# A change to a kernel

A Trainium2 kernel in Tile for eight cores. Each change is traced through the code before it is run; then its result is given, and at the end why.

## The inputs

From the reference program:

~~~python
kernel_name = 'mk_seq_postln_d1_jaxref_r4_ab91af'
_drawn_inputs = setup_float32
def setup_float32(seed: int=0):
    np.random.seed(seed)
    _w = jnp.asarray
    def _L0_attn_setup():
        import jax, jax.numpy as jnp
        import numpy as np
        H, HKV, HD = (16, 4, 128)
        def _rope(x, cos, sin):
            xr = x.reshape(*x.shape[:-1], HD // 2, 2)
            a, b = (xr[..., 0], xr[..., 1])
            c = cos[None, :, None, :]
            s = sin[None, :, None, :]
            return jnp.stack([a * c - b * s, a * s + b * c], axis=-1).reshape(x.shape)
        key = jax.random.key(0)
        ks = jax.random.split(key, 5)
        B, T, C = (2, 512, 512)
        std = 0.02
        return {'x': jax.random.normal(ks[0], (B, T, C), jnp.float32), 'Wq': jax.random.normal(ks[1], (C, H * HD), jnp.float32) * std, 'bq': jnp.zeros((H * HD,), jnp.float32), 'Wk': jax.random.normal(ks[2], (C, HKV * HD), jnp.float32) * std, 'bk': jnp.zeros((HKV * HD,), jnp.float32), 'Wv': jax.random.normal(ks[3], (C, HKV * HD), jnp.float32) * std, 'bv': jnp.zeros((HKV * HD,), jnp.float32), 'Wo': jax.random.normal(ks[4], (H * HD, C), jnp.float32) * std, 'bo': jnp.zeros((C,), jnp.float32)}
    _L0_attn_in = _L0_attn_setup()
    def _L0_ffn_setup():
        import jax, jax.numpy as jnp
        import numpy as np
        TOP_K = 8
        CAPACITY = 256
        key = jax.random.key(0)
        k1, k2, k3, k4 = jax.random.split(key, 4)
        B, S, H, E, I = (2, 256, 512, 64, 192)
        hidden_states = jax.random.normal(k1, (B, S, H), dtype=jnp.float32)
        router_weight = jax.random.normal(k2, (E, H), dtype=jnp.float32) * 0.02
        gate_up_proj = jax.random.normal(k3, (E, H, 2 * I), dtype=jnp.float32) * 0.02
        down_proj = jax.random.normal(k4, (E, I, H), dtype=jnp.float32) * 0.02
        return {'hidden_states': hidden_states, 'router_weight': router_weight, 'gate_up_proj': gate_up_proj, 'down_proj': down_proj}
    _L0_ffn_in = _L0_ffn_setup()
    _d = {'L0_attn_x': _L0_attn_in['x'], 'L0_attn_Wq': _L0_attn_in['Wq'], 'L0_attn_bq': _L0_attn_in['bq'], 'L0_attn_Wk': _L0_attn_in['Wk'], 'L0_attn_bk': _L0_attn_in['bk'], 'L0_attn_Wv': _L0_attn_in['Wv'], 'L0_attn_bv': _L0_attn_in['bv'], 'L0_attn_Wo': _L0_attn_in['Wo'], 'L0_attn_bo': _L0_attn_in['bo'], 'L0_ffn_router_weight': _L0_ffn_in['router_weight'], 'L0_ffn_gate_up_proj': _L0_ffn_in['gate_up_proj'], 'L0_ffn_down_proj': _L0_ffn_in['down_proj']}
    _x0 = _d['L0_attn_x']
    _d['L0_attn_x'] = jax.random.normal(jax.random.fold_in(jax.random.key(0), 1), (1, 2048, 512), dtype=_x0.dtype)
    del _x0
    return _d
def setup_float32(seed=0):
    import zlib
    import numpy as np
    out = dict(_drawn_inputs(seed))
    spreads = {'L0_attn_bq': (0.0, 0.8),
     'L0_attn_bk': (0.0, 0.8),
     'L0_attn_bv': (0.0, 0.1),
     'L0_attn_bo': (0.0, 0.1)}
    factors = {'L0_attn_Wq': 3.572,
     'L0_attn_Wk': 3.514,
     'L0_ffn_router_weight': 5.471,
     'L0_ffn_gate_up_proj': 4.936,
     'L0_ffn_down_proj': 4.934}
    for name, (base, spread) in spreads.items():
        noise = np.random.default_rng([zlib.crc32(name.encode()), seed]).standard_normal(out[name].shape)
        drawn = base * np.exp(spread * noise) if base else spread * noise
        out[name] = jnp.asarray(drawn.astype(out[name].dtype))
    for name, factor in factors.items():
        out[name] = (out[name] * factor).astype(out[name].dtype)
    return out
def setup_inputs():
    return {k: jnp.asarray(v).astype(jnp.bfloat16) for k, v in setup_float32(0).items()}
~~~

## The kernel

This version passes the check below.

~~~python
import contextlib
import ml_dtypes
import numpy as np
import concourse.bass as bass
from concourse import mybir
BF = mybir.dt.bfloat16
F32 = mybir.dt.float32
I32 = mybir.dt.int32
U32 = mybir.dt.uint32
FR = mybir.dt.float32r
KM = 64.0
A = mybir.ActivationFunctionType
O = mybir.AluOpType
X = mybir.AxisListType.X
G8 = [list(range(8))]
T, C, NB = 2048, 512, 16
def input_shard_spec():
    return {
        "L0_attn_Wk": (None, ("core_a", "core_b")),
        "L0_attn_bk": (("core_a", "core_b"),),
        "L0_attn_Wv": (None, ("core_a", "core_b")),
        "L0_attn_bv": (("core_a", "core_b"),),
        "L0_attn_Wq": (None, "hbm"),
        "L0_attn_bq": ("hbm",),
        "L0_ffn_gate_up_proj": (("core_a", "core_b", "hbm"), None, None),
        "L0_ffn_down_proj": (("core_a", "core_b", "hbm"), None, None),
    }
CONST = {}
def _consts():
    bf = ml_dtypes.bfloat16
    p = np.arange(128)
    cols = {}
    cols["ident"] = np.eye(128)
    cols["ustrict"] = (p[:, None] < p[None, :]).astype(float)
    cols["ones"] = np.ones((128, 128))
    cols["iota1"] = np.tile(np.arange(16.0)[None], (128, 1))
    cols["iota2"] = np.tile(np.arange(16.0)[None] + 1, (128, 1))
    cols["diag"] = (p[:, None] // 16 == np.arange(8)[None]).astype(float)
    cols["delta"] = (p[:, None] % 16 == np.arange(16)[None]).astype(float)
    b = np.arange(16)
    cols["bidx"] = np.tile(1.0 + b[None].astype(float), (128, 1))
    cols["diagx"] = np.tile(np.repeat(cols["diag"], 16, 1), (1, 3))
    cols["neg"] = np.where(p[:, None] > p[None, :], -1e30, 0.0)
    off, out = {}, []
    pos = 0
    for k, v in cols.items():
        off[k] = (pos, v.shape[1])
        out.append(v)
        pos += v.shape[1]
    packed = np.concatenate(out, 1).astype(bf)
    pf = np.zeros((128, 2), np.float32)
    pf[:, 0] = p
    pf[:, 1] = 2048 + p
    d = np.arange(128)
    theta = (1.0 / 10000.0 ** (np.arange(0, 128, 2, dtype=np.float32) / np.float32(128))).astype(np.float32)
    fr = (np.arange(T, dtype=np.float32)[:, None] * theta[None, :]).astype(np.float32)
    cos = np.cos(fr.astype(np.float64)).T[d // 2]
    sin = np.sin(fr.astype(np.float64)).T[d // 2] * np.where(d % 2 == 0, -1.0, 1.0)[:, None]
    tab = np.stack([cos, sin], 1).astype(np.float32)
    tab = tab.reshape(128, 2, 4, 512).transpose(2, 0, 1, 3)
    return off, packed, pf, tab
def kernel(tc, ins, outs):
    nc = tc.nc
    off, packed, pf, tab = _consts()
    c_packed = nc.inline_tensor(packed, name="c_packed")
    c_pf = nc.inline_tensor(pf, name="c_pf")
    c_tab = nc.inline_tensor(np.ascontiguousarray(tab.reshape(4 * 128, 1024)), name="c_tab")
    c_idf = nc.inline_tensor(np.eye(128, dtype=np.float32), name="c_idf")
    x_d = ins["L0_attn_x"][0]
    out_d = outs[0][0]
    pid = nc.partition_id()
    x1_d = nc.dram_tensor("x1_d", [T, C], BF)
    y_d = nc.dram_tensor("y_d", [T + 128, C], BF)
    with tc.sbuf_pool(name="cst", bufs=1) as cst, tc.sbuf_pool(name="wk", bufs=2) as wk:
        def T1(shape, dt, name, tag=None):
            return cst.tile(shape, dt, name=name, tag=tag or name)
        cp = T1([128, packed.shape[1]], BF, "cp")
        nc.scalar.dma_start(out=cp[:], in_=c_packed[:, :])
        x_sb = T1([128, NB, C], BF, "x_sb", tag="big0")
        xv = x_d.rearrange("(b p) c -> p b c", p=128)
        tab_sb = T1([128, 4, 2, 512], F32, "tab_sb", tag="big1")
        def cc(k):
            return cp[:, off[k][0]:off[k][0] + off[k][1]]
        ident = cc("ident")
        j = pid // 2
        wq = T1([128, 4, 2, 128], BF, "wq")
        wqv = ins["L0_attn_Wq"].rearrange("(a p) n -> p a n", p=128)
        wk_sb = T1([128, 4, 128], BF, "wk_sb")
        wv_sb = T1([128, 4, 128], BF, "wv_sb")
        bqk = T1([128, 3], BF, "bqk")
        bv = T1([128, 128], BF, "bv")
        idf = T1([128, 128], F32, "idf")
        bo = T1([128, C], BF, "bo")
        pfs = T1([128, 2], F32, "pfs")
        rw = T1([64, C], BF, "rw")
        xo = T1([128, 2, C], BF, "xo")
        zt = T1([128, C], BF, "zt")
        def load_x(i):
            nc.sync.dma_start(out=x_sb[:, 4 * i:4 * i + 4, :], in_=xv[:, 4 * i:4 * i + 4, :])
        def load_tab(i):
            nc.sync.dma_start(out=tab_sb[:, i], in_=c_tab[128 * i:128 * i + 128, :].rearrange("p (s t) -> p s t", s=2))
        load_x(0)
        nc.scalar.dma_start(out=wk_sb[:], in_=ins["L0_attn_Wk"].rearrange("(a p) n -> p a n", p=128))
        with nc.allow_non_contiguous_dma(reason="bias columns"):
            nc.scalar.dma_start(out=bqk[:, 2:3], in_=ins["L0_attn_bk"][:].rearrange("(p o) -> p o", o=1))
            for i in range(2):
                nc.scalar.dma_start(out=bqk[:, i:i + 1], in_=ins["L0_attn_bq"][bass.ds(j * 128 + 512 * i, 128)].rearrange("(p o) -> p o", o=1))
        load_tab(0)
        for i in range(2):
            nc.scalar.dma_start(out=wq[:, :, i, :], in_=wqv[:, :, bass.ds(j * 128 + 512 * i, 128)])
        nc.scalar.dma_start(out=wv_sb[:], in_=ins["L0_attn_Wv"].rearrange("(a p) n -> p a n", p=128))
        bqkf = T1([128, 3], F32, "bqkf")
        nc.vector.tensor_copy(bqkf[:, 0:2], bqk[:, 0:2])
        nc.vector.tensor_scalar(bqkf[:, 2:3], bqk[:, 2:3], KM, None, op0=O.mult)
        nc.scalar.dma_start(out=bv[:], in_=ins["L0_attn_bv"][:].rearrange("(o n) -> o n", o=1).to_broadcast([128, 128]))
        nc.scalar.dma_start(out=idf[:], in_=c_idf[:, :])
        nc.gpsimd.memset(zt[:], 0.0)
        zd = y_d[:, :].rearrange("(a p) c -> p a c", p=128)
        for i in range(1, 4):
            load_x(i)
            load_tab(i)
        wo = T1([128, 16, C], FR, "wo")
        wov = ins["L0_attn_Wo"].rearrange("(h p) n -> p h n", p=128)
        for h in range(0, 16, 4):
            nc.gpsimd.dma_start(out=wo[:, h:h + 4, :], in_=wov[:, h:h + 4, :])
        nc.sync.dma_start(out=bo[:], in_=ins["L0_attn_bo"][:].rearrange("(o n) -> o n", o=1).to_broadcast([128, C]))
        nc.sync.dma_start(out=pfs[:], in_=c_pf[:, :])
        nc.sync.dma_start(out=rw[:], in_=ins["L0_ffn_router_weight"][:, :])
        for c in range(2):
            nc.sync.dma_start(out=xo[:, c, :], in_=x_d[bass.ds(pid * 128 + 1024 * c, 128), :])
        nc.sync.dma_start(out=zd, in_=zt[:].unsqueeze(1).to_broadcast([128, 17, C]))
        es = contextlib.ExitStack()
        at = es.enter_context(tc.sbuf_pool(name="at", bufs=2))
        xT = T1([128, 4, T], BF, "xT", tag="big2")
        kk = T1([128, 2, T], FR, "kk")
        vr = T1([128, NB, 128], FR, "vr")
        ones32 = T1([128, 128], F32, "ones32")
        nc.vector.memset(ones32[:], 1.0)
        onesr = T1([128, 128], FR, "onesr")
        nc.vector.tensor_copy(onesr[:], ones32[:])
        mone = T1([128, 1], F32, "mone")
        nc.gpsimd.memset(mone[:], -1.0)
        osend = {}
        D = T1([128, 2, 3, 16], F32, "D")
        wrT = T1([128, 4, 64], FR, "wrT")
        xb = T1([128, 2, C], F32, "xb")
        x1 = T1([128, 2, C], F32, "x1")
        x1b = T1([128, 2, C], BF, "x1b")
        msend = T1([128, 2, 8, 2, 8], BF, "msend")
        mrecv = T1([128, 2, 8, 16], BF, "mrecv")
        mhalf = T1([128, 1], F32, "mhalf")
        nc.vector.memset(mhalf[:], -0.5)
        SWAP = [i ^ 1 for i in range(32)]
        with tc.psum_pool(name="psS", bufs=2) as psS, tc.psum_pool(name="psV", bufs=2) as psV, tc.psum_pool(name="psM", bufs=2) as psM:
            def transpose_x(g):
                ps = psM.tile([128, 4, 256], BF, name="mi")
                for bb in range(2):
                    for a in range(4):
                        nc.tensor.transpose(ps[:, a, bb * 128:bb * 128 + 128], x_sb[:, 2 * g + bb, a * 128:a * 128 + 128], ident)
                if g % 2 == 0:
                    nc.vector.tensor_copy(xT[:, :, g * 256:g * 256 + 256], ps[:])
                else:
                    nc.scalar.copy(xT[:, :, g * 256:g * 256 + 256], ps[:])
            def proj(n, s):
                ps = psM.tile([128, 512], F32, name="mi")
                for a in range(4):
                    w = wq[:, a, s, :] if s < 2 else wk_sb[:, a, :]
                    nc.tensor.matmul(ps[:], lhsT=w, rhs=xT[:, a, n * 512:n * 512 + 512], start=(a == 0), stop=(a == 3))
                raw = at.tile([128, 512], F32, name="raw")
                nc.scalar.activation(raw[:], ps[:], A.Identity, bias=bqkf[:, s:s + 1], scale=1.0 if s < 2 else KM)
                sw = at.tile([128, 512], F32, name="sw")
                nc.vector.stream_shuffle(sw[:].bitcast(U32), raw[:].bitcast(U32), SWAP)
                nc.gpsimd.tensor_tensor(out=raw[:], in0=raw[:], in1=tab_sb[:, n, 0], op=O.mult)
                nc.vector.tensor_tensor(out=sw[:], in0=sw[:], in1=tab_sb[:, n, 1], op=O.mult)
                nc.vector.tensor_tensor(out=raw[:], in0=raw[:], in1=sw[:], op=O.add)
                if s < 2:
                    aa = at.tile([128, 2, 512], FR, name="aa", bufs=3)
                    nc.scalar.activation(aa[:, 0], raw[:], A.Copy, scale=1.0 - 1.0 / KM)
                    nc.vector.tensor_tensor(out=aa[:, 1], in0=raw[:], in1=aa[:, 0], op=O.subtract)
                    return aa
                b1 = kk[:, 0, n * 512:n * 512 + 512]
                nc.scalar.activation(b1, raw[:], A.Copy, scale=1.0 / KM)
                nc.vector.scalar_tensor_tensor(kk[:, 1, n * 512:n * 512 + 512], b1, -(KM - 1.0), raw[:], op0=O.mult, op1=O.add)
            def projv(n):
                ps = psM.tile([128, 4, 128], F32, name="mi")
                for t in range(4):
                    for a in range(4):
                        nc.tensor.matmul(ps[:, t, :], lhsT=xT[:, a, n * 512 + t * 128:n * 512 + t * 128 + 128], rhs=wv_sb[:, a, :], start=(a == 0), stop=(a == 3))
                nc.vector.tensor_tensor(out=vr[:, 4 * n:4 * n + 4, :], in0=ps[:], in1=bv[:].unsqueeze(1).to_broadcast([128, 4, 128]), op=O.add)
            def attn(n, i, aa, fillers):
                if (n // 2, i) not in osend:
                    osend[n // 2, i] = T1([128, 8, 128], FR, f"osend{n // 2}{i}", tag=f"osend{i}")
                os = osend[n // 2, i]
                pv = psV.tile([128, 512], F32, name="pv")
                acc = at.tile([128, 2, 512], F32, name="acc", tag="acc", bufs=2)
                accr = at.tile([128, 2, 512], FR, name="accr", bufs=1)
                nc.gpsimd.memset(acc[:, 1, 0:128], 0.0)
                ng = 2 * n + 2
                groups = [(4 * n, 4 * n + 1), (4 * n + 2, 4 * n + 3)] + [(2 * g, 2 * g + 1) for g in range(2 * n)]
                def scores(g):
                    s = psS.tile([128, 2, 512], F32, name="s")
                    p = at.tile([128, 2, 512], FR, name="p", bufs=3)
                    for jj, kc in enumerate(groups[g]):
                        lo = max(0, kc - 4 * n) * 128
                        for u in range(2):
                            nc.tensor.matmul(s[:, jj, lo:512], lhsT=kk[:, u, kc * 128:kc * 128 + 128], rhs=aa[:, u, lo:512], start=(u == 0), stop=(u == 1 and kc < 4 * n), skip_group_check=True)
                        if kc >= 4 * n:
                            nc.tensor.matmul(s[:, jj, lo:lo + 128], lhsT=ident, rhs=cc("neg"), start=False, stop=True, skip_group_check=True)
                    if g >= 2:
                        nc.scalar.activation(p[:], s[:], A.Exp, scale=0.25)
                    else:
                        for jj, kc in enumerate(groups[g]):
                            lo = (kc - 4 * n) * 128
                            nc.scalar.activation(p[:, jj, lo:512], s[:, jj, lo:512], A.Exp, scale=0.25)
                    return p
                def pvmm(g, p):
                    for jj, kc in enumerate(groups[g]):
                        lo = max(0, kc - 4 * n) * 128
                        nc.tensor.matmul(pv[:, lo:512], lhsT=vr[:, kc, :], rhs=p[:, jj, lo:512], start=(g == 0 and jj == 0), stop=(g == ng - 1 and jj == 1), skip_group_check=True)
                    last = accr if g == ng - 1 else acc
                    if g == 0:
                        nc.vector.tensor_copy(acc[:, 0, :], p[:, 0, :])
                        nc.vector.tensor_copy(acc[:, 1, 128:512], p[:, 1, 128:512])
                    elif g == 1:
                        nc.vector.tensor_tensor(out=acc[:, 0, 256:512], in0=acc[:, 0, 256:512], in1=p[:, 0, 256:512], op=O.add)
                        nc.vector.tensor_tensor(out=acc[:, 1, 384:512], in0=acc[:, 1, 384:512], in1=p[:, 1, 384:512], op=O.add)
                        if last is accr:
                            nc.vector.tensor_copy(accr[:], acc[:])
                    else:
                        nc.vector.tensor_tensor(out=last[:], in0=acc[:], in1=p[:], op=O.add)
                ps_ = [scores(0), scores(1)]
                for g in range(2, ng):
                    ps_.append(scores(g))
                    pvmm(g - 2, ps_[g - 2])
                    if fillers:
                        fillers.pop(0)()
                for g in range(ng - 2, ng):
                    pvmm(g, ps_[g])
                    if fillers and n == 0:
                        fillers.pop(0)()
                while fillers:
                    fillers.pop(0)()
                def fin1():
                    lp = psM.tile([128, 4, 2], F32, name="mi")
                    for t in range(4):
                        for jj in range(2):
                            nc.tensor.matmul(lp[:, t, :], lhsT=accr[:, jj, t * 128:t * 128 + 128], rhs=onesr[:, 0:2], start=(jj == 0), stop=(jj == 1))
                    rl = at.tile([128, 4], F32, name="rl")
                    nc.vector.reciprocal(rl[:].unsqueeze(2), lp[:, :, 0:1])
                    rr = at.tile([128, 4], FR, name="rr")
                    nc.vector.tensor_copy(rr[:], rl[:])
                    nc.vector.tensor_tensor(out=rl[:], in0=rl[:], in1=rr[:], op=O.subtract)
                    rd = at.tile([128, 2, 4, 128], FR, name="rd", tag="acc", bufs=2)
                    idb = idf[:].unsqueeze(1).to_broadcast([128, 4, 128])
                    nc.gpsimd.tensor_tensor(out=rd[:, 1], in0=idb, in1=rl[:].unsqueeze(2).to_broadcast([128, 4, 128]), op=O.mult)
                    nc.vector.tensor_tensor(out=rd[:, 0], in0=idb, in1=rr[:].unsqueeze(2).to_broadcast([128, 4, 128]), op=O.mult)
                    st["rd"] = rd
                def fin2():
                    rd = st.pop("rd")
                    lb = psM.tile([128, 512], F32, name="mi")
                    for u in range(2):
                        nc.tensor.matmul(lb[:], lhsT=onesr[:], rhs=rd[:, u].rearrange("p t q -> p (t q)"), start=(u == 0), stop=(u == 1))
                    ls = at.tile([128, 512], F32, name="ls", tag="raw")
                    nc.scalar.copy(ls[:], lb[:])
                    nc.vector.tensor_tensor(out=os[:, (4 * n) % 8:(4 * n) % 8 + 4, :], in0=pv[:].rearrange("p (t q) -> p t q", t=4), in1=ls[:].rearrange("p (t q) -> p t q", t=4), op=O.mult)
                return [fin1, fin2]
            def setup_misc():
                ps = psM.tile([128, 4, 64], BF, name="mi")
                for a in range(4):
                    nc.tensor.transpose(ps[:, a, :], rw[:, a * 128:a * 128 + 128], ident[0:64, 0:64])
                nc.vector.tensor_copy(wrT[:], ps[:])
                nc.gpsimd.tensor_tensor(out=xb[:], in0=xo[:], in1=bo[:].unsqueeze(1).to_broadcast([128, 2, C]), op=O.add)
            def layernorm(dst, src):
                st = wk.tile([128, 6], F32, name="bst")
                nc.vector.bn_stats(st[:], src)
                mv = wk.tile([128, 2], F32, name="bmv")
                nc.vector.bn_aggr(mv[:], st[:])
                rs = wk.tile([128, 1], F32, name="brs")
                nc.vector.tensor_scalar(mv[:, 1:2], mv[:, 1:2], 1e-5, None, op0=O.add)
                nc.gpsimd.tensor_tensor(out=rs[:], in0=mv[:, 1:2], in1=mhalf[:], op=O.pow)
                nc.vector.tensor_scalar(dst, src, mv[:, 0:1], rs[:], op0=O.subtract, op1=O.mult)
            def exch(c, i):
                orv = T1([128, 8, 128], FR, f"orecv{c}{i}", tag=f"orecv{i}")
                with tc.collective(replica_groups=G8, shared_outs=[orv[:]], sems=1) as col:
                    inc = col.remote_dma_broadcast_einops(orv[:], osend[c, i][:], remote_sem=col.sems[0], rearrange="R p S f -> S p R f")
                    col.wait_inc(col.sems[0], inc, acquire=[orv[:]])
                osend[c, i, "r"] = orv
            def oproj(c, i):
                orv = osend[c, i, "r"]
                ps = psM.tile([128, 512], F32, name="mi")
                for r in range(8):
                    h = 8 * (r % 2) + 4 * i + r // 2
                    nc.tensor.matmul(ps[:], lhsT=orv[:, r, :], rhs=wo[:, h, :], start=(r == 0), stop=(r == 7))
                xp = xb[:, c, :]
                nc.vector.tensor_tensor(out=xp, in0=ps[:], in1=xb[:, c, :], op=O.add)
            def post(c):
                layernorm(x1[:, c, :], xb[:, c, :])
                nc.scalar.copy(x1b[:, c, :], x1[:, c, :])
                xdst = x1_d[c * 1024:(c + 1) * 1024, :]
                with tc.collective(replica_groups=G8, shared_outs=[mrecv[:, c], xdst], sems=2) as col:
                    inc1 = col.remote_dma_broadcast_einops(xdst, x1b[:, c, :], remote_sem=col.sems[1], repeat="R p f -> S (R p) f")
                    router(c)
                    inc0 = col.remote_dma_broadcast_einops(mrecv[:, c], msend[:, c].rearrange("p s k e -> p s (k e)"), remote_sem=col.sems[0], rearrange="R p S f -> S p R f")
                    col.wait_inc(col.sems[0], inc0, acquire=[mrecv[:, c]])
                    col.wait_inc(col.sems[1], inc1, acquire=[xdst])
            def router(c):
                ps = psM.tile([128, 4, 128], F32, name="mi")
                for a in range(4):
                    nc.tensor.transpose(ps[:, a, :], x1[:, c, a * 128:a * 128 + 128], idf[:])
                x1T = at.tile([128, 2, 4, 128], FR, name="x1T", tag="p", bufs=3)
                nc.scalar.copy(x1T[:, 0], ps[:])
                nc.vector.tensor_tensor(out=x1T[:, 1], in0=ps[:], in1=x1T[:, 0], op=O.subtract)
                psl = psM.tile([128, 64], F32, name="mi")
                for a in range(4):
                    for u in range(2):
                        nc.tensor.matmul(psl[:], lhsT=x1T[:, u, a, :], rhs=wrT[:, a, :], start=(a == 0 and u == 0), stop=(a == 3 and u == 1))
                lg = wk.tile([128, 64], F32, name="lg")
                nc.vector.tensor_copy(lg[:], psl[:])
                mx = wk.tile([128, 8], F32, name="mx")
                nc.vector.max(mx[:], lg[:])
                rep = wk.tile([128, 64], F32, name="rep")
                nc.vector.match_replace(rep[:], mx[:], lg[:], -3.0e38)
                msk = wk.tile([128, 64], F32, name="msk")
                nc.vector.tensor_tensor(out=msk[:], in0=rep[:], in1=lg[:], op=O.not_equal)
                nmx = wk.tile([128, 1], F32, name="nmx")
                nc.vector.tensor_scalar(nmx[:], mx[:, 0:1], -1.0, None, op0=O.mult)
                ex = wk.tile([128, 64], F32, name="ex")
                nc.scalar.activation(ex[:], lg[:], A.Exp, bias=nmx[:])
                sm = wk.tile([128, 1], F32, name="sm")
                wex = wk.tile([128, 64], F32, name="wex")
                nc.vector.scalar_tensor_tensor(wex[:], ex[:], 1.0, msk[:], op0=O.mult, op1=O.mult, accum_out=sm[:])
                rsm = wk.tile([128, 1], F32, name="rsm")
                nc.vector.reciprocal(rsm[:], sm[:])
                nc.vector.tensor_copy(msend[:, c, :, 0, :], msk[:].rearrange("p (s e) -> p s e", s=8))
                nc.vector.tensor_scalar(msend[:, c, :, 1, :], wex[:].rearrange("p (s e) -> p s e", s=8), rsm[:], None, op0=O.mult)
            def route(c):
                psP = psM.tile([128, 8, 8], F32, name="mi")
                def M(u, n):
                    return mrecv[:, u // 8, u % 8:u % 8 + n, 0:8]
                nc.tensor.matmul(psP[:], lhsT=cc("ustrict"), rhs=M(8 * c, 8), start=True, stop=False, skip_group_check=True)
                ops = []
                for d in range(1, 8 * c + 8):
                    lo = max(8 * c, d)
                    s0, s1 = lo - d, 8 * c + 8 - d
                    cuts = sorted({s0, s1} | ({8} if s0 < 8 < s1 else set()))
                    for u, v in zip(cuts[:-1], cuts[1:]):
                        ops.append((u + d - 8 * c, u, v - u))
                for q, (o0, u, n) in enumerate(ops):
                    nc.tensor.matmul(psP[:, o0:o0 + n, :], lhsT=cc("ones"), rhs=M(u, n), start=False, stop=(q == len(ops) - 1), skip_group_check=True)
                pi = wk.tile([128, 64], I32, name="pi")
                nc.vector.tensor_copy(pi[:], psP[:].rearrange("p b e -> p (b e)"))
                ii = wk.tile([128, 64], I32, name="ii")
                nc.vector.tensor_single_scalar(ii[:], pi[:], 15, O.bitwise_and)
                ji = wk.tile([128, 64], I32, name="ji")
                nc.vector.tensor_single_scalar(ji[:], pi[:], 4, O.arith_shift_right)
                ib = wk.tile([128, 64], BF, name="ib")
                nc.scalar.copy(ib[:], ii[:])
                jb = wk.tile([128, 64], BF, name="jb")
                nc.vector.scalar_tensor_tensor(jb[:].rearrange("p (b e) -> p b e", b=8), ji[:].rearrange("p (b e) -> p b e", b=8), 1.0, mrecv[:, c, :, 0:8], op0=O.add, op1=O.mult)
                R = wk.tile([128, 3, 64, 16], BF, name="R", bufs=1)
                occ = R[:, 2]
                nc.vector.tensor_tensor(out=occ, in0=jb[:].unsqueeze(2).to_broadcast([128, 64, 16]), in1=cc("iota2").unsqueeze(1).to_broadcast([128, 64, 16]), op=O.is_equal)
                ohi = wk.tile([128, 64, 16], BF, name="ohi", bufs=1)
                nc.vector.tensor_tensor(out=ohi[:], in0=ib[:].unsqueeze(2).to_broadcast([128, 64, 16]), in1=cc("iota1").unsqueeze(1).to_broadcast([128, 64, 16]), op=O.is_equal)
                nc.gpsimd.tensor_tensor(out=R[:, 1].rearrange("p (b e) j -> p b (e j)", b=8), in0=occ.rearrange("p (b e) j -> p b (e j)", b=8), in1=cc("bidx")[:, 8 * c:8 * c + 8].unsqueeze(2).to_broadcast([128, 8, 128]), op=O.mult)
                nc.vector.tensor_scalar(R[:, 0], occ, pfs[:, 0:1], None, op0=O.mult)
                nc.vector.tensor_tensor(out=occ.rearrange("p (b e) j -> p b e j", b=8), in0=occ.rearrange("p (b e) j -> p b e j", b=8), in1=mrecv[:, c, :, 8:16].unsqueeze(3).to_broadcast([128, 8, 8, 16]), op=O.mult)
                psD = psM.tile([128, 3, 128], F32, name="mi")
                for b in range(8):
                    nc.tensor.matmul(psD[:], lhsT=ohi[:, 8 * b:8 * b + 8, :].rearrange("p e i -> p (e i)"), rhs=R[:, :, 8 * b:8 * b + 8, :].rearrange("p q e j -> p q (e j)"), start=(b == 0), stop=(b == 7))
                Dm = wk.tile([128, 3, 8, 16], F32, name="Dm", bufs=1)
                nc.vector.tensor_tensor(out=Dm[:].rearrange("p q e j -> p (q e j)"), in0=psD[:].rearrange("p q n -> p (q n)"), in1=cc("diagx"), op=O.mult)
                nc.vector.tensor_reduce(out=D[:, c], in_=Dm[:].rearrange("p q e j -> p q j e"), axis=X, op=O.add)
            def load_experts():
                wl = {}
                wgu0 = T1([128, 4, 4, 384], BF, "wgu0", tag="kk")
                wgu1 = T1([128, 4, 4, 384], BF, "wgu1", tag="big1")
                wd = T1([128, 2, 8, C], BF, "wd", tag="big2")
                for e in range(8):
                    nc.sync.dma_start(out=(wgu0, wgu1)[e // 4][:, e % 4], in_=ins["L0_ffn_gate_up_proj"][e].rearrange("(a p) f -> p a f", p=128))
                nc.sync.dma_start(out=wd[:, 0], in_=ins["L0_ffn_down_proj"][:, 0:128, :].rearrange("e p f -> p e f"))
                nc.sync.dma_start(out=wd[0:64, 1], in_=ins["L0_ffn_down_proj"][:, 128:192, :].rearrange("e p f -> p e f"))
                return wgu0, wgu1, wd
            st = {}
            def prj(n, i):
                st[n, i] = proj(n, i)
            def trans(n):
                transpose_x(2 * n)
                transpose_x(2 * n + 1)
            trans(0)
            proj(0, 2)
            prj(0, 0)
            projv(0)
            prj(0, 1)
            fin = []
            for n in range(4):
                nxt = []
                if n < 3:
                    nxt = [lambda n=n: trans(n + 1), lambda n=n: proj(n + 1, 2), lambda n=n: projv(n + 1), lambda n=n: prj(n + 1, 0)]
                if n == 3:
                    nxt = [lambda: oproj(0, 0), lambda: oproj(0, 1), lambda: post(0)]
                fin = attn(n, 0, st[n, 0], fin + nxt)
                nxt = []
                if n < 3:
                    nxt = [lambda n=n: prj(n + 1, 1)]
                if n == 0:
                    nxt.append(setup_misc)
                if n == 2:
                    nxt = nxt + [lambda: exch(0, 0), lambda: exch(0, 1)]
                if n == 3:
                    nxt = [lambda: exch(1, 0), lambda: route(0), lambda: oproj(1, 0)]
                fin = attn(n, 1, st[n, 1], fin + nxt)
            for fn in fin:
                fn()
            wgu0, wgu1, wd = load_experts()
            exch(1, 1)
            oproj(1, 1)
            post(1)
            route(1)
            L = wk.tile([128, 48, 16], BF, name="L", bufs=1)
            Ds = wk.tile([128, 48], F32, name="Ds")
            nc.vector.tensor_tensor(out=Ds[:], in0=D[:, 0].rearrange("p q j -> p (q j)"), in1=D[:, 1].rearrange("p q j -> p (q j)"), op=O.add)
            nc.vector.tensor_tensor(out=L[:], in0=Ds[:].unsqueeze(2).to_broadcast([128, 48, 16]), in1=cc("delta").unsqueeze(1).to_broadcast([128, 48, 16]), op=O.mult)
            psI = psM.tile([128, 3, 2, 8], F32, name="mi")
            for q in (1, 0, 2):
                for jh in range(2):
                    nc.tensor.matmul(psI[:, q, jh, :], lhsT=L[:, q * 16 + jh * 8:q * 16 + jh * 8 + 8, :].rearrange("p j i -> p (j i)"), rhs=cc("diag"), start=True, stop=True)
            idxg = T1([128, 2, 8], I32, "idxg")
            idxs = T1([128, 2, 8], I32, "idxs")
            wS = T1([128, 2, 8], F32, "wS")
            I3 = wk.tile([128, 3, 16], F32, name="I3")
            nc.vector.tensor_copy(I3[:], psI[:].rearrange("p q h e -> p q (h e)"))
            b0 = wk.tile([128, 16], F32, name="b0")
            nc.vector.tensor_scalar(b0[:], I3[:, 1, :], 1.0, 0.0, op0=O.subtract, op1=O.max)
            tok = wk.tile([128, 16], F32, name="tok")
            nc.vector.scalar_tensor_tensor(tok[:], b0[:], 128.0, I3[:, 0, :], op0=O.mult, op1=O.add)
            nc.vector.tensor_copy(idxg[:].rearrange("p h e -> p (h e)"), tok[:])
            t2 = wk.tile([128, 16], F32, name="t2")
            nc.vector.tensor_scalar(t2[:], I3[:, 1, :], 0.5, pfs[:, 1:2], op0=O.is_lt, op1=O.mult)
            nc.vector.tensor_tensor(out=tok[:], in0=t2[:], in1=tok[:], op=O.add)
            nc.vector.tensor_copy(idxs[:].rearrange("p h e -> p (h e)"), tok[:])
            nc.vector.tensor_copy(wS[:].rearrange("p h e -> p (h e)"), I3[:, 2, :])
        es.close()
        ex = es.enter_context(tc.sbuf_pool(name="ex", bufs=2))
        with tc.psum_pool(name="psE", bufs=2) as psE:
            for e in range(8):
                xeT = ex.tile([128, 4, 256], BF, name="xeT")
                pst = psE.tile([128, 4, 256], BF, name="pst")
                for jh in range(2):
                    xg = ex.tile([128, C], BF, name="xg", bufs=4)
                    nc.gpsimd.indirect_dma_start(out=xg[:], out_offset=None, in_=x1_d[:, :], in_offset=bass.IndirectOffsetOnAxis(ap=idxg[:, jh, e:e + 1].bitcast(U32), axis=0))
                    for a in range(4):
                        nc.tensor.transpose(pst[:, a, jh * 128:jh * 128 + 128], xg[:, a * 128:a * 128 + 128], ident)
                nc.vector.tensor_copy(xeT[:], pst[:])
                pg0 = psE.tile([128, 2, 256], F32, name="pg0")
                pg1 = psE.tile([64, 2, 256], F32, name="pg1")
                for dst, f0, m in ((pg0[:, 0, :], 0, 128), (pg0[:, 1, :], 192, 128), (pg1[:, 0, :], 128, 64), (pg1[:, 1, :], 320, 64)):
                    for a in range(4):
                        nc.tensor.matmul(dst, lhsT=(wgu0, wgu1)[e // 4][:, e % 4, a, f0:f0 + m], rhs=xeT[:, a, :], start=(a == 0), stop=(a == 3))
                hs0 = ex.tile([128, 256], BF, name="hs0")
                hs1 = ex.tile([64, 256], BF, name="hs1")
                h0 = ex.tile([128, 256], BF, name="h0")
                h1 = ex.tile([64, 256], BF, name="h1")
                nc.scalar.activation(hs0[:], pg0[:, 0, :], A.Silu)
                nc.vector.tensor_tensor(out=h0[:], in0=pg0[:, 1, :], in1=hs0[:], op=O.mult)
                nc.scalar.activation(hs1[:], pg1[:, 0, :], A.Silu)
                nc.vector.tensor_tensor(out=h1[:], in0=pg1[:, 1, :], in1=hs1[:], op=O.mult)
                for jh in range(2):
                    py = psE.tile([128, C], F32, name="py")
                    nc.tensor.matmul(py[:], lhsT=h0[:, jh * 128:jh * 128 + 128], rhs=wd[:, 0, e, :], start=True, stop=False)
                    nc.tensor.matmul(py[:], lhsT=h1[:, jh * 128:jh * 128 + 128], rhs=wd[0:64, 1, e, :], start=False, stop=True)
                    ys = ex.tile([128, C], BF, name="ys", bufs=4)
                    nc.scalar.activation(ys[:], py[:], A.Copy, scale=wS[:, jh, e:e + 1])
                    sc = nc.gpsimd.indirect_dma_start(out=y_d[:, :], out_offset=bass.IndirectOffsetOnAxis(ap=idxs[:, jh, e:e + 1].bitcast(U32), axis=0), in_=ys[:], in_offset=None, compute_op=O.add)
                    if jh == 0:
                        sc0 = sc
                    else:
                        tc.declare_no_dep(sc.ins, sc0.ins, reason="slots of one expert hold different tokens; empty slots go to a trash row each")
        with tc.psum_pool(name="psF", bufs=2) as psF:
            yr = T1([128, 2, 8, C], BF, "yr", tag="big0")
            oall = T1([128, 2, 8, C], BF, "oall", tag="big2")
            with tc.collective(replica_groups=G8, shared_outs=[yr[:]], sems=2) as col:
                for c in range(2):
                    inc = col.remote_dma_broadcast_einops(yr[:, c], y_d[c * 1024:(c + 1) * 1024, :], remote_sem=col.sems[c], rearrange="R (S p) f -> S p R f")
                for c in range(2):
                    col.wait_inc(col.sems[c], inc, acquire=[yr[:, c]])
            ob = ex.tile([128, 2, C], BF, name="ob")
            for c in range(2):
                ps = psF.tile([128, C], F32, name="psy")
                for r in range(8):
                    nc.tensor.matmul(ps[:], lhsT=ident, rhs=yr[:, c, r, :], start=(r == 0), stop=(r == 7))
                z = ex.tile([128, C], F32, name="z", tag="f32row")
                nc.vector.tensor_tensor(out=z[:], in0=ps[:], in1=x1[:, c, :], op=O.add)
                st = ex.tile([128, 6], F32, name="bst")
                nc.vector.bn_stats(st[:], z[:])
                mv = ex.tile([128, 2], F32, name="bmv")
                nc.vector.bn_aggr(mv[:], st[:])
                rs = ex.tile([128, 1], F32, name="brs")
                nc.vector.tensor_scalar(mv[:, 1:2], mv[:, 1:2], 1e-5, None, op0=O.add)
                nc.gpsimd.tensor_tensor(out=rs[:], in0=mv[:, 1:2], in1=mhalf[:], op=O.pow)
                nc.vector.tensor_scalar(ob[:, c, :], z[:], mv[:, 0:1], rs[:], op0=O.subtract, op1=O.mult)
            with tc.collective(replica_groups=G8, shared_outs=[oall[:]], sems=2) as col:
                for c in range(2):
                    inc = col.remote_dma_broadcast_einops(oall[:, c], ob[:, c, :], remote_sem=col.sems[c], repeat="R p f -> S p R f")
                for c in range(2):
                    col.wait_inc(col.sems[c], inc, acquire=[oall[:, c]])
            for c in range(2):
                eng = nc.sync if c == 0 else nc.scalar
                eng.dma_start(out=out_d[c * 1024:(c + 1) * 1024, :].rearrange("(r p) f -> p r f", p=128), in_=oall[:, c])
        es.close()
~~~

## The check

Each version is built for the chip and then run in the instruction-level simulator with its race detector on. The run must end, and the outputs must be finite and agree with the reference within bounds. A version can fail by a data race, a semaphore race, a deadlock, NaN or inf, wrong values, a read of memory that it has not written, or a refusal by the build. The simulator fills memory that was never written with NaN and refuses most reads of bytes that still belong to an earlier tile. Tile gives a tile its slot at its first write; tiles of one tag take their slots in the order in which the code first writes them, while other ready work may be reordered; a deadlock over slots is found when the kernel is built. The race detector takes semaphore waits and drains, with what follows from them, as order. Queue order serves between TensorE's matmuls and transposes, except in the row-tile case below; on another engine it does not order a compute instruction's write after an earlier compute instruction's read, whatever the distance. It also counts as data races, when nothing orders them, two engines on one PSUM bank and 32-partition quadrant, reads included; two matmuls from different row tiles of one tiling mode into one bank and quadrant; and two Pool instructions in which different Q7 cores both read or both write the same 16 partitions, the cores being counted from each operand's start partition. A wait on an engine's compute instruction covers its earlier compute instructions. Most reads of SBUF or PSUM bytes last written under another tensor's name are refused, padding included.

## Change 1, to the kernel above

~~~diff
--- before.py
+++ after.py
@@ -105,30 +105,31 @@
             nc.scalar.dma_start(out=bqk[:, 2:3], in_=ins["L0_attn_bk"][:].rearrange("(p o) -> p o", o=1))
             for i in range(2):
                 nc.scalar.dma_start(out=bqk[:, i:i + 1], in_=ins["L0_attn_bq"][bass.ds(j * 128 + 512 * i, 128)].rearrange("(p o) -> p o", o=1))
-        load_tab(0)
         for i in range(2):
             nc.scalar.dma_start(out=wq[:, :, i, :], in_=wqv[:, :, bass.ds(j * 128 + 512 * i, 128)])
         nc.scalar.dma_start(out=wv_sb[:], in_=ins["L0_attn_Wv"].rearrange("(a p) n -> p a n", p=128))
+        load_tab(0)
         bqkf = T1([128, 3], F32, "bqkf")
         nc.vector.tensor_copy(bqkf[:, 0:2], bqk[:, 0:2])
         nc.vector.tensor_scalar(bqkf[:, 2:3], bqk[:, 2:3], KM, None, op0=O.mult)
         nc.scalar.dma_start(out=bv[:], in_=ins["L0_attn_bv"][:].rearrange("(o n) -> o n", o=1).to_broadcast([128, 128]))
         nc.scalar.dma_start(out=idf[:], in_=c_idf[:, :])
-        nc.gpsimd.memset(zt[:], 0.0)
-        zd = y_d[:, :].rearrange("(a p) c -> p a c", p=128)
         for i in range(1, 4):
             load_x(i)
             load_tab(i)
-        wo = T1([128, 16, C], FR, "wo")
-        wov = ins["L0_attn_Wo"].rearrange("(h p) n -> p h n", p=128)
-        for h in range(0, 16, 4):
-            nc.gpsimd.dma_start(out=wo[:, h:h + 4, :], in_=wov[:, h:h + 4, :])
         nc.sync.dma_start(out=bo[:], in_=ins["L0_attn_bo"][:].rearrange("(o n) -> o n", o=1).to_broadcast([128, C]))
         nc.sync.dma_start(out=pfs[:], in_=c_pf[:, :])
         nc.sync.dma_start(out=rw[:], in_=ins["L0_ffn_router_weight"][:, :])
         for c in range(2):
             nc.sync.dma_start(out=xo[:, c, :], in_=x_d[bass.ds(pid * 128 + 1024 * c, 128), :])
-        nc.sync.dma_start(out=zd, in_=zt[:].unsqueeze(1).to_broadcast([128, 17, C]))
+        wo = T1([128, 16, C], FR, "wo")
+        def late_loads():
+            wov = ins["L0_attn_Wo"].rearrange("(h p) n -> p h n", p=128)
+            for h in range(0, 16, 4):
+                nc.vector.tensor_copy(wo[:, h:h + 4, 0:1], xT[:, 0:4, 1024:1025])
+                nc.gpsimd.dma_start(out=wo[:, h:h + 4, :], in_=wov[:, h:h + 4, :])
+            nc.vector.tensor_scalar(zt[:], xT[:, 0, 1536:2048], 0.0, None, op0=O.mult)
+            nc.sync.dma_start(out=y_d[:, :].rearrange("(a p) c -> p a c", p=128), in_=zt[:].unsqueeze(1).to_broadcast([128, 17, C]))
         es = contextlib.ExitStack()
         at = es.enter_context(tc.sbuf_pool(name="at", bufs=2))
         xT = T1([128, 4, T], BF, "xT", tag="big2")
@@ -144,7 +145,7 @@
         D = T1([128, 2, 3, 16], F32, "D")
         wrT = T1([128, 4, 64], FR, "wrT")
         xb = T1([128, 2, C], F32, "xb")
-        x1 = T1([128, 2, C], F32, "x1")
+        x1 = xb
         x1b = T1([128, 2, C], BF, "x1b")
         msend = T1([128, 2, 8, 2, 8], BF, "msend")
         mrecv = T1([128, 2, 8, 16], BF, "mrecv")
@@ -157,10 +158,7 @@
                 for bb in range(2):
                     for a in range(4):
                         nc.tensor.transpose(ps[:, a, bb * 128:bb * 128 + 128], x_sb[:, 2 * g + bb, a * 128:a * 128 + 128], ident)
-                if g % 2 == 0:
-                    nc.vector.tensor_copy(xT[:, :, g * 256:g * 256 + 256], ps[:])
-                else:
-                    nc.scalar.copy(xT[:, :, g * 256:g * 256 + 256], ps[:])
+                nc.scalar.copy(xT[:, :, g * 256:g * 256 + 256], ps[:])
             def proj(n, s):
                 ps = psM.tile([128, 512], F32, name="mi")
                 for a in range(4):
@@ -172,7 +170,7 @@
                 nc.vector.stream_shuffle(sw[:].bitcast(U32), raw[:].bitcast(U32), SWAP)
                 nc.gpsimd.tensor_tensor(out=raw[:], in0=raw[:], in1=tab_sb[:, n, 0], op=O.mult)
                 nc.vector.tensor_tensor(out=sw[:], in0=sw[:], in1=tab_sb[:, n, 1], op=O.mult)
-                nc.vector.tensor_tensor(out=raw[:], in0=raw[:], in1=sw[:], op=O.add)
+                nc.gpsimd.tensor_tensor(out=raw[:], in0=raw[:], in1=sw[:], op=O.add)
                 if s < 2:
                     aa = at.tile([128, 2, 512], FR, name="aa", bufs=3)
                     nc.scalar.activation(aa[:, 0], raw[:], A.Copy, scale=1.0 - 1.0 / KM)
@@ -196,6 +194,9 @@
                 accr = at.tile([128, 2, 512], FR, name="accr", bufs=1)
                 nc.gpsimd.memset(acc[:, 1, 0:128], 0.0)
                 ng = 2 * n + 2
+                pool_g = list(range(2, ng - 1, 2)) if n >= 2 else []
+                if pool_g:
+                    accp = at.tile([128, 2, 512], FR, name="accp", bufs=1)
                 groups = [(4 * n, 4 * n + 1), (4 * n + 2, 4 * n + 3)] + [(2 * g, 2 * g + 1) for g in range(2 * n)]
                 def scores(g):
                     s = psS.tile([128, 2, 512], F32, name="s")
@@ -226,6 +227,11 @@
                         nc.vector.tensor_tensor(out=acc[:, 1, 384:512], in0=acc[:, 1, 384:512], in1=p[:, 1, 384:512], op=O.add)
                         if last is accr:
                             nc.vector.tensor_copy(accr[:], acc[:])
+                    elif g in pool_g:
+                        if g == 2:
+                            nc.gpsimd.tensor_copy(accp[:], p[:])
+                        else:
+                            nc.gpsimd.tensor_tensor(out=accp[:], in0=accp[:], in1=p[:], op=O.add)
                     else:
                         nc.vector.tensor_tensor(out=last[:], in0=acc[:], in1=p[:], op=O.add)
                 ps_ = [scores(0), scores(1)]
@@ -243,8 +249,9 @@
                 def fin1():
                     lp = psM.tile([128, 4, 2], F32, name="mi")
                     for t in range(4):
-                        for jj in range(2):
-                            nc.tensor.matmul(lp[:, t, :], lhsT=accr[:, jj, t * 128:t * 128 + 128], rhs=onesr[:, 0:2], start=(jj == 0), stop=(jj == 1))
+                        srcs = [accr[:, 0], accr[:, 1]] + ([accp[:, 0], accp[:, 1]] if pool_g else [])
+                        for q, sa in enumerate(srcs):
+                            nc.tensor.matmul(lp[:, t, :], lhsT=sa[:, t * 128:t * 128 + 128], rhs=onesr[:, 0:2], start=(q == 0), stop=(q == len(srcs) - 1))
                     rl = at.tile([128, 4], F32, name="rl")
                     nc.vector.reciprocal(rl[:].unsqueeze(2), lp[:, :, 0:1])
                     rr = at.tile([128, 4], FR, name="rr")
@@ -253,7 +260,7 @@
                     rd = at.tile([128, 2, 4, 128], FR, name="rd", tag="acc", bufs=2)
                     idb = idf[:].unsqueeze(1).to_broadcast([128, 4, 128])
                     nc.gpsimd.tensor_tensor(out=rd[:, 1], in0=idb, in1=rl[:].unsqueeze(2).to_broadcast([128, 4, 128]), op=O.mult)
-                    nc.vector.tensor_tensor(out=rd[:, 0], in0=idb, in1=rr[:].unsqueeze(2).to_broadcast([128, 4, 128]), op=O.mult)
+                    nc.gpsimd.tensor_tensor(out=rd[:, 0], in0=idb, in1=rr[:].unsqueeze(2).to_broadcast([128, 4, 128]), op=O.mult)
                     st["rd"] = rd
                 def fin2():
                     rd = st.pop("rd")
@@ -371,16 +378,18 @@
                 Dm = wk.tile([128, 3, 8, 16], F32, name="Dm", bufs=1)
                 nc.vector.tensor_tensor(out=Dm[:].rearrange("p q e j -> p (q e j)"), in0=psD[:].rearrange("p q n -> p (q n)"), in1=cc("diagx"), op=O.mult)
                 nc.vector.tensor_reduce(out=D[:, c], in_=Dm[:].rearrange("p q e j -> p q j e"), axis=X, op=O.add)
-            def load_experts():
-                wl = {}
-                wgu0 = T1([128, 4, 4, 384], BF, "wgu0", tag="kk")
-                wgu1 = T1([128, 4, 4, 384], BF, "wgu1", tag="big1")
-                wd = T1([128, 2, 8, C], BF, "wd", tag="big2")
-                for e in range(8):
-                    nc.sync.dma_start(out=(wgu0, wgu1)[e // 4][:, e % 4], in_=ins["L0_ffn_gate_up_proj"][e].rearrange("(a p) f -> p a f", p=128))
-                nc.sync.dma_start(out=wd[:, 0], in_=ins["L0_ffn_down_proj"][:, 0:128, :].rearrange("e p f -> p e f"))
-                nc.sync.dma_start(out=wd[0:64, 1], in_=ins["L0_ffn_down_proj"][:, 128:192, :].rearrange("e p f -> p e f"))
-                return wgu0, wgu1, wd
+            def load_experts(part):
+                if part == 0:
+                    wgu1 = T1([128, 4, 4, 384], BF, "wgu1", tag="big1")
+                    wd = T1([128, 2, 8, C], BF, "wd", tag="big2")
+                    st["wgu"], st["wd"] = [None, wgu1], wd
+                    for k in range(2):
+                        nc.sync.dma_start(out=wd[64 - 64 * k:128 - 64 * k, 0], in_=ins["L0_ffn_down_proj"][:, 64 * k:64 * k + 64, :].rearrange("e p f -> p e f"))
+                    nc.sync.dma_start(out=wd[64:128, 1], in_=ins["L0_ffn_down_proj"][:, 128:192, :].rearrange("e p f -> p e f"))
+                else:
+                    st["wgu"][0] = T1([128, 4, 4, 384], BF, "wgu0", tag="kk")
+                for e in range(4):
+                    nc.sync.dma_start(out=st["wgu"][1 - part][:, e], in_=ins["L0_ffn_gate_up_proj"][e + 4 - 4 * part].rearrange("(a p) f -> p a f", p=128))
             st = {}
             def prj(n, i):
                 st[n, i] = proj(n, i)
@@ -405,14 +414,16 @@
                     nxt = [lambda n=n: prj(n + 1, 1)]
                 if n == 0:
                     nxt.append(setup_misc)
+                if n == 1:
+                    nxt.append(late_loads)
                 if n == 2:
                     nxt = nxt + [lambda: exch(0, 0), lambda: exch(0, 1)]
                 if n == 3:
-                    nxt = [lambda: exch(1, 0), lambda: route(0), lambda: oproj(1, 0)]
+                    nxt = [lambda: load_experts(0), lambda: exch(1, 0), lambda: route(0), lambda: oproj(1, 0)]
                 fin = attn(n, 1, st[n, 1], fin + nxt)
             for fn in fin:
                 fn()
-            wgu0, wgu1, wd = load_experts()
+            load_experts(1)
             exch(1, 1)
             oproj(1, 1)
             post(1)
@@ -443,7 +454,7 @@
         es.close()
         ex = es.enter_context(tc.sbuf_pool(name="ex", bufs=2))
         with tc.psum_pool(name="psE", bufs=2) as psE:
-            for e in range(8):
+            for e in (4, 5, 6, 7, 0, 1, 2, 3):
                 xeT = ex.tile([128, 4, 256], BF, name="xeT")
                 pst = psE.tile([128, 4, 256], BF, name="pst")
                 for jh in range(2):
@@ -453,22 +464,24 @@
                         nc.tensor.transpose(pst[:, a, jh * 128:jh * 128 + 128], xg[:, a * 128:a * 128 + 128], ident)
                 nc.vector.tensor_copy(xeT[:], pst[:])
                 pg0 = psE.tile([128, 2, 256], F32, name="pg0")
-                pg1 = psE.tile([64, 2, 256], F32, name="pg1")
-                for dst, f0, m in ((pg0[:, 0, :], 0, 128), (pg0[:, 1, :], 192, 128), (pg1[:, 0, :], 128, 64), (pg1[:, 1, :], 320, 64)):
+                pg1 = psE.tile([128, 256], F32, name="pg1")
+                w = st["wgu"][e // 4][:, e % 4]
+                for dst, f in ((pg0[:, 0, :], 0), (pg0[:, 1, :], 128), (pg1[:], 256)):
                     for a in range(4):
-                        nc.tensor.matmul(dst, lhsT=(wgu0, wgu1)[e // 4][:, e % 4, a, f0:f0 + m], rhs=xeT[:, a, :], start=(a == 0), stop=(a == 3))
-                hs0 = ex.tile([128, 256], BF, name="hs0")
-                hs1 = ex.tile([64, 256], BF, name="hs1")
+                        nc.tensor.matmul(dst, lhsT=w[:, a, f:f + 128], rhs=xeT[:, a, :], start=(a == 0), stop=(a == 3))
+                hs = ex.tile([128, 2, 256], BF, name="hs")
                 h0 = ex.tile([128, 256], BF, name="h0")
-                h1 = ex.tile([64, 256], BF, name="h1")
-                nc.scalar.activation(hs0[:], pg0[:, 0, :], A.Silu)
-                nc.vector.tensor_tensor(out=h0[:], in0=pg0[:, 1, :], in1=hs0[:], op=O.mult)
-                nc.scalar.activation(hs1[:], pg1[:, 0, :], A.Silu)
-                nc.vector.tensor_tensor(out=h1[:], in0=pg1[:, 1, :], in1=hs1[:], op=O.mult)
+                h1 = ex.tile([128, 256], BF, name="h1")
+                nc.scalar.activation(hs[64:128, 0], pg0[0:64, 0, :], A.Silu)
+                nc.vector.tensor_tensor(out=h0[64:128, :], in0=pg0[64:128, 1, :], in1=hs[64:128, 0], op=O.mult)
+                nc.scalar.activation(hs[0:64, 0], pg0[64:128, 0, :], A.Silu)
+                nc.vector.tensor_tensor(out=h0[0:64, :], in0=pg1[0:64, :], in1=hs[0:64, 0], op=O.mult)
+                nc.scalar.activation(hs[64:128, 1], pg0[0:64, 1, :], A.Silu)
+                nc.vector.tensor_tensor(out=h1[64:128, :], in0=pg1[64:128, :], in1=hs[64:128, 1], op=O.mult)
                 for jh in range(2):
                     py = psE.tile([128, C], F32, name="py")
-                    nc.tensor.matmul(py[:], lhsT=h0[:, jh * 128:jh * 128 + 128], rhs=wd[:, 0, e, :], start=True, stop=False)
-                    nc.tensor.matmul(py[:], lhsT=h1[:, jh * 128:jh * 128 + 128], rhs=wd[0:64, 1, e, :], start=False, stop=True)
+                    nc.tensor.matmul(py[:], lhsT=h0[:, jh * 128:jh * 128 + 128], rhs=st["wd"][:, 0, e, :], start=True, stop=False)
+                    nc.tensor.matmul(py[:], lhsT=h1[64:128, jh * 128:jh * 128 + 128], rhs=st["wd"][64:128, 1, e, :], start=False, stop=True)
                     ys = ex.tile([128, C], BF, name="ys", bufs=4)
                     nc.scalar.activation(ys[:], py[:], A.Copy, scale=wS[:, jh, e:e + 1])
                     sc = nc.gpsimd.indirect_dma_start(out=y_d[:, :], out_offset=bass.IndirectOffsetOnAxis(ap=idxs[:, jh, e:e + 1].bitcast(U32), axis=0), in_=ys[:], in_offset=None, compute_op=O.add)
@@ -499,11 +512,10 @@
                 nc.vector.tensor_scalar(mv[:, 1:2], mv[:, 1:2], 1e-5, None, op0=O.add)
                 nc.gpsimd.tensor_tensor(out=rs[:], in0=mv[:, 1:2], in1=mhalf[:], op=O.pow)
                 nc.vector.tensor_scalar(ob[:, c, :], z[:], mv[:, 0:1], rs[:], op0=O.subtract, op1=O.mult)
-            with tc.collective(replica_groups=G8, shared_outs=[oall[:]], sems=2) as col:
-                for c in range(2):
-                    inc = col.remote_dma_broadcast_einops(oall[:, c], ob[:, c, :], remote_sem=col.sems[c], repeat="R p f -> S p R f")
-                for c in range(2):
-                    col.wait_inc(col.sems[c], inc, acquire=[oall[:, c]])
+            for c in range(2):
+                with tc.collective(replica_groups=G8, shared_outs=[oall[:, c]], sems=1) as col:
+                    inc = col.remote_dma_broadcast_einops(oall[:, c], ob[:, c, :], remote_sem=col.sems[0], repeat="R p f -> S p R f")
+                    col.wait_inc(col.sems[0], inc, acquire=[oall[:, c]])
             for c in range(2):
                 eng = nc.sync if c == 0 else nc.scalar
                 eng.dma_start(out=out_d[c * 1024:(c + 1) * 1024, :].rearrange("(r p) f -> p r f", p=128), in_=oall[:, c])
~~~

### Trace

1. The hunks, in order.
 a. `load_tab(0)` moves below the wq and wv loads. It stays on the sync queue and writes tab_sb, tag big1.
 b. The memset of `zt`, the four `wo` cast loads and the zeroing DMA of y_d leave the prologue. A closure `late_loads` holds them now, with reads of xT[:, 0:4, 1024:1025] and xT[:, 0, 1536:2048].
 c. `x1 = xb`: one [128,2,512] F32 buffer fewer.
 d. `transpose_x`: all evacuations go on ScalarE.
 e. `proj`: the final add goes to Pool.
 f. `attn`: new tile accp (FR, bufs=1, 4096 B), list pool_g, Pool copies and adds.
 g. `fin1`: two or four matmuls per t, and rd[:, 0] built on Pool.
 h. `load_experts(part)`: wgu1 (big1), wd (big2), then wgu0 (kk); wd partition halves swapped.
 i. Fillers: `late_loads` at n == 1, `load_experts(0)` at n == 3.
 j. Expert order 4..7, 0..3; pg1 is [128,256]; hs, h0 and h1 are halved over partitions 0-63 and 64-127.
 k. The final collective is split in two, one per c, with one semaphore each.

2. Hunk a. Does any reader of tab_sb[:, 0] precede its load in the code? The first is `proj(0, 2)`, much later. Closed by that position.

3. Hunk c. `layernorm(x1[:, c, :], xb[:, c, :])` is now in place. `bn_stats` reads src, and the last `tensor_scalar(dst, src, ...)` reads and writes identical addresses element by element. The two-port mode splits source and destination at the same halfway point, so no element is overwritten before its own read. Is xb[:, c] needed unnormalised afterwards? `oproj(0, *)` is traced before `post(0)`, and `oproj(1, *)` touches xb[:, 1] only, before `post(1)`. The final `z` reads the normalised row. Values hold.

4. Hunks d and e. ScalarE reads PSUM bf16 and writes SBUF bf16, which is legal. The Pool add has raw and sw, both SBUF F32, and its output in raw. The same partitions fall on the same cores, so no cross-core read arises. The following `activation` reads raw under the same name. Legal and ordered by the tile dependencies.

5. Hunk f. n = 2: ng = 6, pool_g = [2, 4]; groups 3 and 5 go to acc and accr. n = 3: ng = 8, pool_g = [2, 4, 6]; groups 3, 5 and 7 go to acc and accr. The last group ng-1 is odd and never in pool_g, so accr is always written. g == 2 copies all of p, whose 1024 columns were fully written by the single Exp for g >= 2. Every group is summed once. For n = 0, g == 1 is last and the accr copy remains.

6. Can the single accp slot deadlock? In attn(2,1), the trip g = 2 runs `pvmm(0)` and then pops the fin1 of attn(2,0), which reads the old accp. The new accp is first written in `pvmm(2)`, at trip g = 4. The old reader therefore precedes the new first write in the code, and the slot can be freed. attn(3,0) behaves the same. No cycle.

7. Hunk g. For n = 2, each t runs q = 0..3 with start at q = 0 and stop at q = 3. The four t regions share one bank but run one after another, so a later start clears bits and not the finished data; the Trainium skill's PSUM page says only the bits are cleared. rd[:, 0] on Pool reads idf and rr, both in SBUF. Fine.

8. Hunk h. Is `wd` placed in big2 while xT is still read? xT's last readers are `proj(3, *)` and `projv(3)`, traced within the n = 2 calls; `load_experts(0)` runs in attn(3,1). tab_sb's last reader is `prj(3, 1)`, in attn(2,1), also earlier. wgu0 takes 12288 B of kk's 16384 B, after the attention's last score. Closed by those positions.

9. Hunk j, indices. Columns 0-191 are gate and 192-383 are up. pg0[:, 0] holds gate 0-127. pg0[:, 1] holds gate 128-191 on partitions 0-63 and up 0-63 on 64-127. pg1 holds up 64-127, then up 128-191. h0[64:128] is gate 0-63 times up 0-63, and wd[64:128, 0] holds rows 0-63 (k = 0). h0[0:64] pairs 64-127 with wd[0:64, 0] (k = 1). h1[64:128] pairs 128-191 with wd[64:128, 1]. wd[0:64, 1], h1[0:64] and hs[0:64, 1] stay unwritten, and no line reads them.

10. Row tiles in py: the first matmul uses all 128 rows and the second rows 64-127. Those are two tiling modes, and every 64-row matmul in psE uses the same row tile. PSUM: pst, pg0, pg1 and py take one bank each, times 2, which is eight banks. Fits.

11. Hunk k. Each collective names oall[:, c] as its shared output and acquires exactly that half, with its own semaphore. The output DMAs read each half after its acquire. No shared count remains.

12. Hunks b and i: who writes xT before `late_loads` reads it? `transpose_x(g)` writes columns g*256 to g*256+255, and `trans(n)` calls g = 2n and 2n+1. So trans(0) gives 0-511, trans(1) 512-1023, trans(2) 1024-1535 and trans(3) 1536-2047. In the loop, `trans(n + 1)` is a filler of attn(n, 0): trans(1) in attn(0,0), trans(2) in attn(1,0), trans(3) in attn(2,0). `late_loads` is appended under `if n == 1:` to the second list, so it is popped inside attn(1,1).

13. The `tensor_copy` into wo reads column 1024, written by trans(2) in attn(1,0): covered. All of wo is then overwritten by the four cast DMAs before `oproj(0, 0)`. The zeroing line is `nc.vector.tensor_scalar(zt[:], xT[:, 0, 1536:2048], 0.0, None, op0=O.mult)`. It reads columns 1536-2047, and trans(3) has not been traced. Could the scheduler place trans(3) first? In program order this is a read followed by a write, so the tracked dependency makes the write of trans(3) wait for the read. Does another tile fill those bytes? Tag big2 holds only xT, then wd, then oall, so no earlier tile wrote them under any name.

14. The consequence: those 512 bf16 columns are unwritten on all 128 partitions. The simulator holds NaN there, and NaN times 0.0 is NaN, so zt would not be zero. The DMA would spread it over all 17 blocks of y_d, the expert scatters add onto it, and every output row would be NaN if the run went that far. The read in attn(1,1) comes first.

15. Weighing. The accp rotation, the in-place layernorm, the swapped expert halves and the split collective all close. The zt line reads xT columns that only the next iteration fills, on every schedule and every core. The forecast is a failure as a read of never-written memory; a NaN report is the nearest alternative label for the same fault.

Verdict before the run: it reads memory that it has not written, or goes out of bounds (chance of passing: 3 in 100).

### Result

The version read memory that it had not written, or went out of bounds.

~~~text
concourse.bass_interp.WorkerFailure: Worker process crashed during simulation: 1 (exit code 1), 2 (exit code 1), 3 (exit code 1), 4 (exit code 1), 5 (exit code 1), 6 (exit code 1), 7 (exit code 1), 8 (exit code 1)
Worker 1 raised RuntimeError: Attempt to read data for sbuf tensor xT_151 (id: 22) accessed memory that's uninitialized
(The other workers' errors are in this exception's `raised`, and on stderr.)
~~~

## Trying a fix

Steps 12 to 14 found it: `late_loads` runs in attn(1,1) and zeroes `zt` from xT columns 1536-2047, which only trans(3) fills; the message names xT_151 uninitialized. A repair needs columns already written: 1024-1535, from trans(2), keep the deferred zeroing in place.

~~~diff
--- before.py
+++ after.py
@@ -129,5 +129,5 @@
                 nc.vector.tensor_copy(wo[:, h:h + 4, 0:1], xT[:, 0:4, 1024:1025])
                 nc.gpsimd.dma_start(out=wo[:, h:h + 4, :], in_=wov[:, h:h + 4, :])
-            nc.vector.tensor_scalar(zt[:], xT[:, 0, 1536:2048], 0.0, None, op0=O.mult)
+            nc.vector.tensor_scalar(zt[:], xT[:, 0, 1024:1536], 0.0, None, op0=O.mult)
             nc.sync.dma_start(out=y_d[:, :].rearrange("(a p) c -> p a c", p=128), in_=zt[:].unsqueeze(1).to_broadcast([128, 17, C]))
         es = contextlib.ExitStack()
~~~

`trans(2)` is a filler of attn(1,0), so both of its ScalarE copies precede the new read and the tracked dependency orders them. The range is still 512 columns of finite values, so `zt` becomes zero. No tile or byte of space is added. The remaining risk is a fault that the early stop hid, in the accp slot, the expert loads into big1 and big2, or the split collective; all three close when read, so a pass is likely. Chance of passing: 87 in 100.

The patched version passed the check.

The run confirms that reading columns 1024-1535 removes the fault, and that no other part of change 1 fails in the simulator; the patched version was not run on a chip. The patch cures the fault, since the source is now written. It keeps the deferred zeroing inside `late_loads` and gives up only the tie to trans(3)'s columns: the fill may follow trans(2) instead. No other place needs mending.

## Why change 1 failed

The deciding rule is the check's: a version can fail by a read of memory that it has not written, and here the VectorE read of `xT` is refused. The tracked dependency on a write later in program order only makes that write wait for the read; it supplies no data. Before the change `nc.gpsimd.memset(zt[:], 0.0)` protected these lines, because a memset reads nothing.

On a chip (not run) the read takes leftover SBUF bytes. Times 0.0 these give zero if finite but NaN if they encode NaN or inf, and zt seeds every row block of y_d, so correctness would hang on stale contents.

The trace in hindsight. The forecast was right. Steps 12 and 13 decided it: the column ranges of trans(0) to trans(3) against the place where `late_loads` is popped. Step 7's matmul count, step 9's gate and up pairing and step 10's eight banks agree with the printed lines. The patched version differs only in the columns read for zt, so its pass settles for the simulator the doubts closed in steps 3, 6, 8, 9, 10 and 11: in-place layernorm, single accp slot, early expert loads, swapped halves, row tiles and split collective. The NaN spread of step 14 did not come to a run; the refused read came first.

To carry over. When a zero fill is replaced by a multiply by 0.0 to delay it, check that every byte read is written, with finite values, by code traced before the read; a later write only waits for that read.
